# A change to a kernel

A Trainium2 kernel in raw Bass for eight cores. Each change is traced through the code before it is run; then its result is given, and at the end why.

## The inputs

From the reference program:

~~~python
kernel_name = 'mk_sandwich_d1_jaxref_1024_83c07e'
def setup_inputs(seed: int = 0):
    np.random.seed(seed)
    _w = jnp.asarray
    def _L0_attn_setup():
        import jax, jax.numpy as jnp
        import numpy as np
        D_MODEL = 1024
        NUM_HEADS = 16
        WINDOW = 128
        DISP = WINDOW // 2
        SHIFTED = True
        NEG = -9000000000000000.0
        def _create_mask(w):
            m = np.ones((w, w), dtype=np.float32)
            m[:DISP, -DISP:] = 0.0
            m[-DISP:, :DISP] = 0.0
            return jnp.asarray(m)
        key = jax.random.key(seed)
        ks = jax.random.split(key, 5)
        b, s, d = (4, 8192, D_MODEL)
        sc = 1.0 / np.sqrt(d)
        return {'x': jax.random.normal(ks[0], (b, s, d), jnp.float32), 'w_qkv': jax.random.normal(ks[1], (d, 3 * d), jnp.float32) * sc, 'b_qkv': jax.random.normal(ks[2], (3 * d,), jnp.float32) * 0.02, 'w_o': jax.random.normal(ks[3], (d, d), jnp.float32) * sc, 'b_o': jax.random.normal(ks[4], (d,), jnp.float32) * 0.02}
    _L0_attn_in = _L0_attn_setup()
    def _L0_ffn_setup():
        import jax, jax.numpy as jnp
        import numpy as np
        B, S, D = (2, 2048, 1024)
        I = 512
        E = 16
        TOP_K = 2
        def _mlp(x, wg, wu, wd):
            return jnp.einsum('bsi,id->bsd', jax.nn.silu(x @ wg) * (x @ wu), wd)
        key = jax.random.key(seed)
        ks = jax.random.split(key, 10)
        sc_d = 1.0 / np.sqrt(D)
        sc_i = 1.0 / np.sqrt(I)
        return {'x': jax.random.normal(ks[0], (B, S, D), dtype=jnp.float32), 'gate_w': jax.random.normal(ks[1], (D, E), dtype=jnp.float32) * sc_d, 'gate_b': jnp.zeros((E,), dtype=jnp.float32), 'shared_wg': jax.random.normal(ks[2], (D, I), dtype=jnp.float32) * sc_d, 'shared_wu': jax.random.normal(ks[3], (D, I), dtype=jnp.float32) * sc_d, 'shared_wd': jax.random.normal(ks[4], (I, D), dtype=jnp.float32) * sc_i, 'experts_wg': jax.random.normal(ks[5], (E, D, I), dtype=jnp.float32) * sc_d, 'experts_wu': jax.random.normal(ks[6], (E, D, I), dtype=jnp.float32) * sc_d, 'experts_wd': jax.random.normal(ks[7], (E, I, D), dtype=jnp.float32) * sc_i}
    _L0_ffn_in = _L0_ffn_setup()
    _d = {
        "L0_attn_x": _L0_attn_in["x"],
        "L0_attn_w_qkv": _L0_attn_in["w_qkv"],
        "L0_attn_b_qkv": _L0_attn_in["b_qkv"],
        "L0_attn_w_o": _L0_attn_in["w_o"],
        "L0_attn_b_o": _L0_attn_in["b_o"],
        "L0_ffn_gate_w": _L0_ffn_in["gate_w"],
        "L0_ffn_gate_b": _L0_ffn_in["gate_b"],
        "L0_ffn_shared_wg": _L0_ffn_in["shared_wg"],
        "L0_ffn_shared_wu": _L0_ffn_in["shared_wu"],
        "L0_ffn_shared_wd": _L0_ffn_in["shared_wd"],
        "L0_ffn_experts_wg": _L0_ffn_in["experts_wg"],
        "L0_ffn_experts_wu": _L0_ffn_in["experts_wu"],
        "L0_ffn_experts_wd": _L0_ffn_in["experts_wd"],
    }
    _x0 = _d["L0_attn_x"]
    _d["L0_attn_x"] = jax.random.normal(jax.random.fold_in(jax.random.key(seed), 1), (8, 4096, 1024), dtype=_x0.dtype)
    del _x0
    return _d
~~~

## The kernel

This version passes the check below. Parts that the changes do not touch are left out, as marked.

~~~python
from contextlib import ExitStack
import numpy as np
import concourse.bass as bass
import concourse.mybir as mybir
F32 = mybir.dt.float32
HALF = mybir.dt.float16
I32 = mybir.dt.int32
U8 = mybir.dt.uint8
NPHALF = np.float16
AF = mybir.ActivationFunctionType
ALU = mybir.AluOpType
AX = mybir.AxisListType
D = 1024
NE = 16
DI = 512
NQ = 2
ST = 128 * NQ
NSEG = 2 * NQ
NSLOT = 4
NCH = 24
NX = 7
GB = 4
C_REV, C_THR, C_LOW, C_J, C_P = 0, 16, 48, 304, 384
NCF = 385
NJ = 80
NOH = 6
SH_SLOT = (NE + 1) % NSLOT
NYB = 5
def build(ntok):
    nc = bass.Bass("TRN2", target_bir_lowering=False)
    NT = ntok // 128
    NG = NT // NQ
    NTILE = 2 * NT + NE - 1
    NSTEP = NTILE - NSLOT + 1
    NSH = NT
    xh = nc.dram_tensor("x", [ntok, D], F32, kind="ExternalInput")
    wqkv = nc.dram_tensor("wqkv", [D, 3 * D], F32, kind="ExternalInput")
    wo = nc.dram_tensor("wo", [D, D], F32, kind="ExternalInput")
    gatew = nc.dram_tensor("gatew", [D, NE], F32, kind="ExternalInput")
    swg = nc.dram_tensor("swg", [D, DI], F32, kind="ExternalInput")
    swu = nc.dram_tensor("swu", [D, DI], F32, kind="ExternalInput")
    swd = nc.dram_tensor("swd", [DI, D], F32, kind="ExternalInput")
    ewg = nc.dram_tensor("ewg", [NE, D, DI], F32, kind="ExternalInput")
    ewu = nc.dram_tensor("ewu", [NE, D, DI], F32, kind="ExternalInput")
    ewd = nc.dram_tensor("ewd", [NE, DI, D], F32, kind="ExternalInput")
    bqk = nc.dram_tensor("bqk", [128, 16], F32, kind="ExternalInput")
    bvcol = nc.dram_tensor("bvcol", [128, 8], F32, kind="ExternalInput")
    borow = nc.dram_tensor("borow", [1, D], F32, kind="ExternalInput")
    gbrow = nc.dram_tensor("gbrow", [1, NE], F32, kind="ExternalInput")
    consth = nc.dram_tensor("consth", [128, 512], HALF, kind="ExternalInput")
    constf = nc.dram_tensor("constf", [128, NCF], F32, kind="ExternalInput")
    outh = nc.dram_tensor("out", [ntok, D], F32, kind="ExternalOutput")
    x2h = nc.dram_tensor("x2h", [ntok, D], F32)
    z2h = nc.dram_tensor("z2h", [ntok, D], HALF)
    yh = nc.dram_tensor("yh", [NTILE * 128, D], F32)
    scr = nc.dram_tensor("scr", [NE + 1, 128, NCH * 512], HALF)
# ... lines 57 to 60 left out
    ctx_z = ExitStack()
    def sb(name, shape, dt, stack=ctx):
        return stack.enter_context(nc.sbuf_tensor(name, shape, dt))
    def sem(name):
        return ctx.enter_context(nc.semaphore(name))
# ... lines 66 to 79 left out
    bnst = sb("bnst", [128, 2, 6], F32)
    mv = sb("mv", [128, 2, 2], F32)
    mva = sb("mva", [128, 6, 2], F32)
    ngm = sb("ngm", [128, 6], F32)
    rsa = sb("rsa", [128, 4], F32)
    nma = sb("nma", [128, 4], F32)
    epsc = sb("epsc", [128, 1], F32)
    mr4 = sb("mr4", [128, 2], F32)
    rstd4 = sb("rstd4", [128, 2], F32)
    ids = cst[:, 0:128]
    ustr = cst[:, 128:256]
    ones = cst[:, 256:384]
    iota = cst[:, 384:512]
    z2_fm = sb("z2_fm", [128, 8, ntok], HALF, ctx_z)
    ctx_z.close()
    zfm = sb("zfm", [128, 2, D], HALF, ctx_z)
    gs = sb("gs", [128, 2, DI], F32, ctx_z)
    hb = sb("hb", [128, 2, DI], HALF, ctx_z)
    hfm = sb("hfm", [128, 2, DI], HALF, ctx_z)
    ysb = sb("ysb", [128, 3, D], F32, ctx_z)
    x2b = sb("x2b", [128, 3, D], F32, ctx_z)
    acc = sb("acc", [128, 2, D], F32, ctx_z)
    ob = sb("ob", [128, 2, D], F32, ctx_z)
    ctx_z.close()
    sb("z2_room", [128, 8, ntok], HALF)
    wqkv_sb = sb("wqkv_sb", [128, 8, 3 * D], HALF, ctx_a)
    wo_sb = sb("wo_sb", [128, 8, D], HALF, ctx_a)
    xr = sb("xr", [128, NX, D], F32, ctx_a)
    z1_tm = sb("z1_tm", [128, 2, D], HALF, ctx_a)
# ... lines 109 to 112 left out
    of = sb("of", [128, 8, ST], HALF, ctx_a)
# ... lines 114 to 138 left out
    cum = sb("cum", [128, NT + 1, NE], HALF, ctx_a)
    ctx_a.close()
    wslot = sb("wslot", [128, NSLOT, NCH * 1024], U8, ctx_b)
# ... lines 142 to 158 left out
    ej = sb("ej", [128, NJ], F32, ctx_r)
    ej_i = sb("ej_i", [128, NJ], I32, ctx_r)
    chg = sb("chg", [128, NJ], F32, ctx_r)
    ixf = sb("ixf", [128, NJ], F32, ctx_r)
    ctx_r.close()
    ctx_y = ExitStack()
    sb("slot_room", [128, 2, NCH * 1024], U8, ctx_y)
    y1b = sb("y1b", [128, NYB, D], F32, ctx_y)
    y2b = sb("y2b", [128, NYB, D], F32, ctx_y)
    ctx_y.close()
    psa = ctx.enter_context(nc.psum_tensor("PSA", [128, 8, 512], F32))
    PS = psa.ap()
    PSH = psa.ap().bitcast(HALF)
# ... lines 172 to 176 left out
    s_conv0 = sem("s_conv0")
    s_conv1 = sem("s_conv1")
    s_x = [sem(f"s_xld{i}") for i in range(NX)]
    s_x2st = [sem(f"s_x2st{i}") for i in range(4)]
    s_z2st = [sem("s_z2st0"), sem("s_z2st1")]
    s_w0 = [sem(f"s_w0_{i}") for i in range(NSLOT)]
    s_wl = [sem(f"s_wl{i}") for i in range(NSLOT)]
    s_zg = [sem(f"s_zg{i}") for i in range(4)]
    s_cvs = sem("s_cvs")
    s_shw = sem("s_shw")
    s_yst = [sem(f"s_yst{i}") for i in range(3)]
    s_y1 = [sem(f"s_y1_{i}") for i in range(NYB)]
    s_y2 = [sem(f"s_y2_{i}") for i in range(NYB)]
    s_x2l = [sem(f"s_x2l{i}") for i in range(3)]
    s_ost = [sem("s_ost0"), sem("s_ost1")]
    s_tr1 = sem("s_tr1")
    s_qk = sem("s_qk")
    s_v = sem("s_v")
    s_s = sem("s_s")
    s_pt = sem("s_pt")
    s_pva = sem("s_pva")
# ... lines 198 to 204 left out
    s_zt = sem("s_zt")
    s_up = sem("s_up")
    s_ht = sem("s_ht")
    s_dn0 = sem("s_dn0")
    s_dn = sem("s_dn")
    s_su = sem("s_su")
    s_sd = sem("s_sd")
    s_qkev = sem("s_qkev")
    s_exp = sem("s_exp")
    s_of = sem("s_of")
    s_ge = sem("s_ge")
    s_z1 = sem("s_z1")
    s_z1fm = sem("s_z1fm")
    s_vev = sem("s_vev")
# ... lines 219 to 226 left out
    s_o = sem("s_o")
# ... lines 228 to 239 left out
    s_zfm = sem("s_zfm")
    s_h = sem("s_h")
    s_hfm = sem("s_hfm")
    s_yd = sem("s_yd")
    s_sh = sem("s_sh")
    s_fa = sem("s_fa")
    s_fin = sem("s_fin")
    s_var = [sem(f"s_var{i}") for i in range(4)]
    s_rstd = sem("s_rstd")
    s_eps = sem("s_eps")
    s_sel = sem("s_sel")
    wq_r = wqkv.rearrange("(k p) f -> p k f", p=128)
    def kpf(s):
        return s.rearrange("(k p) f -> p k f", p=128)
    def flat(t):
        return t.rearrange("p a b -> p (a b)")
    def rows(dram, t, n):
        return dram[128 * t:128 * (t + n), :].rearrange("(q p) d -> p q d", p=128)
    def n_of(j, ring):
        return j // ring + 1
    def prog_gpsimd(gp):
        gp.memset(epsc[:, :], 1e-5).then_inc(s_eps, 1)
        for h in range(4):
            gp.dma_start(out=wqkv_sb[:, 2 * h:2 * h + 2, :],
                         in_=wq_r[:, 2 * h:2 * h + 2, :]).then_inc(s_wqkv, 16)
        gp.dma_start(out=wo_sb[:, :, :], in_=kpf(wo)).then_inc(s_wo_ld, 16)
        gp.dma_start(out=gatew_sb[:, :, :], in_=kpf(gatew)).then_inc(s_gw, 16)
        gp.memset(bobs[:, :], 0.0)
        gp.memset(esel[:, :], 0.0)
        gp.drain()
        gp.memset(esel[0:1, :], 1.0)
        gp.memset(esel[32:33, :], 1.0).then_inc(s_sel, 1)
        gp.dma_start(out=scr[NE][:, 0:4096].rearrange("p (k f) -> p k f", f=512),
                     in_=kpf(swg)).then_inc(s_cvs, 16)
        gp.dma_start(out=scr[NE][:, 4096:8192].rearrange("p (k f) -> p k f", f=512),
                     in_=kpf(swu)).then_inc(s_cvs, 16)
        gp.dma_start(out=scr[NE][:, 8192:12288].rearrange("p (k f) -> p k f", f=D),
                     in_=kpf(swd)).then_inc(s_cvs, 16)
        for e in range(NE):
            s_conv = s_conv0 if e < NSLOT - 1 else s_conv1
            if e >= 1:
                gp.wait_ge(s_x2, NQ * e)
            gp.dma_start(out=scr[e][:, 0:4096].rearrange("p (k f) -> p k f", f=512),
                         in_=kpf(ewg[e])).then_inc(s_conv, 16)
# ... lines 284 to 287 left out
        for r in range(2):
            gp.wait_ge(s_z2st[r], 16 * (NT // 2))
        gp.wait_ge(s_idx, 1)
        for j in range(NTILE):
            if j >= 4:
                gp.wait_ge(s_zt, j - 3)
            gp.indirect_dma_start(
                out=zt[:, j % 4, :], out_offset=None, in_=z2h[:, :],
                in_offset=bass.IndirectOffsetOnAxis(ap=idx[:, j:j + 1], axis=0)).then_inc(s_zg[j % 4], 16)
        for r in range(3):
            gp.wait_ge(s_yst[r], 16 * n_of(NTILE - 1 - (NTILE - 1 - r) % 3, 3))
        for t in range(NT):
            if t >= NYB:
                gp.wait_ge(s_fa, 2 * (t - NYB + 1))
            gp.indirect_dma_start(
                out=y1b[:, t % NYB, :], out_offset=None, in_=yh[:, :],
                in_offset=bass.IndirectOffsetOnAxis(ap=posi[:, 0, t:t + 1], axis=0)).then_inc(s_y1[t % NYB], 16)
            gp.indirect_dma_start(
                out=y2b[:, t % NYB, :], out_offset=None, in_=yh[:, :],
                in_offset=bass.IndirectOffsetOnAxis(ap=posi[:, 1, t:t + 1], axis=0)).then_inc(s_y2[t % NYB], 16)
    def prog_sync(sp):
        def load_x(t):
            sp.dma_start(out=xr[:, t % NX, :], in_=xh[128 * t:128 * (t + 1), :]
                         ).then_inc(s_x[t % NX], 16)
        load_x(0)
        load_x(1)
        sp.dma_start(out=cst[:, :], in_=consth[:, :]).then_inc(s_cst, 16)
        sp.dma_start(out=bqk_sb[:, :], in_=bqk[:, :]).then_inc(s_cst, 16)
        load_x(2)
        load_x(3)
        sp.dma_start(out=cf[:, :], in_=constf[:, :]).then_inc(s_bias, 16)
        sp.dma_start(out=gbb[:, :], in_=gbrow.ap().broadcast_to([128, NE])).then_inc(s_bias, 16)
        sp.dma_start(out=bvc[:, :], in_=bvcol[:, :]).then_inc(s_bias, 16)
        sp.dma_start(out=bobf[0:1, :], in_=borow[:, :]).then_inc(s_bias, 16)
        sp.dma_start(out=bobf[32:33, :], in_=borow[:, :]).then_inc(s_bias, 16)
        for t in range(4, NX):
            load_x(t)
        for t in range(NT):
            if t == NT - NQ:
                sp.wait_ge(s_cvs, 48)
                sp.wait_ge(s_v, 4 * NG)
                sp.dma_start(out=wslot[:, 0, :].bitcast(HALF), in_=scr[NE]).then_inc(s_shw, 16)
                sp.wait_ge(s_conv0, 16 * 3 * (NSLOT - 1))
                sp.dma_start(out=wslot[:, 1, :].bitcast(HALF), in_=scr[0]).then_inc(s_w0[0], 16)
            sp.wait_ge(s_x2, t + 1)
            sp.dma_start(out=x2h[128 * t:128 * (t + 1), :], in_=xr[:, t % NX, :]
# ... lines 334 to 337 left out
            if t + NX < NT:
                sp.wait_ge(s_x2st[t % 4], 16 * n_of(t, 4))
                load_x(t + NX)
        sp.wait_ge(s_wo, NT)
        for r in range(4):
            sp.wait_ge(s_x2st[r], 16 * (NT // 4))
        sp.dma_start(out=wslot[:, 2, :].bitcast(HALF), in_=scr[1]).then_inc(s_w0[1], 16)
        sp.dma_start(out=wslot[:, 3, :].bitcast(HALF), in_=scr[2]).then_inc(s_w0[2], 16)
        sp.wait_ge(s_su, NSH)
        sp.wait_ge(s_conv1, 16 * 3 * (NE - NSLOT + 1))
        sp.dma_start(out=wslot[:, 0, :].bitcast(HALF), in_=scr[3]).then_inc(s_w0[3], 16)
        sp.wait_ge(s_tbl, 1)
        r_src = sp.alloc_register("r_src")
        r_dst = sp.alloc_register("r_dst")
        r_flag = sp.alloc_register("r_flag")
        for j in range(NSTEP):
            sp.reg_load(r_src, t_src[0:1, j:j + 1])
            sp.reg_load(r_dst, t_slot[0:1, j:j + 1])
            sp.reg_load(r_flag, t_flag[0:1, j:j + 1])
            v_src = sp.snap(r_src, min_val=0, max_val=NE)
            v_dst = sp.snap(r_dst, min_val=0, max_val=NSLOT - 1)
            v_flag = sp.snap(r_flag, min_val=0, max_val=1)
            sp.wait_ge(s_dn, j + 1)
            ld = sp.dma_start(
                out=wslot[:, bass.ds(v_dst, 1), :].rearrange("p a f -> p (a f)").bitcast(HALF),
                in_=scr[bass.ds(v_src, 1)].rearrange("a p f -> (a p) f"),
                cond=(v_flag > 0))
            ld.then_inc(s_wl[j % NSLOT], 16)
            a0 = int(ld.ins.outs[0].regref.split("_")[-1])
            a1 = int(ld.ins.ins[0].regref.split("_")[-1])
            for n in range(a0 - 2, a1 + 1, 2):
                sp.free_register(bass.RegisterHandle(f"SP_tmp_{n}", sp.engine))
            for val in (v_src, v_dst, v_flag):
                sp.free_register(val.val)
        def load_x2(t):
            sp.dma_start(out=x2b[:, t % 3, :], in_=x2h[128 * t:128 * (t + 1), :]
                         ).then_inc(s_x2l[t % 3], 16)
        for t in range(3):
            load_x2(t)
        for t in range(NT):
            sp.wait_ge(s_fin, t + 1)
            sp.dma_start(out=outh[128 * t:128 * (t + 1), :], in_=ob[:, t % 2, :]
                         ).then_inc(s_ost[t % 2], 16)
            if t + 3 < NT:
                load_x2(t + 3)
        sp.wait_ge(s_ost[0], 16 * (NT // 2))
        sp.wait_ge(s_ost[1], 16 * (NT // 2))
    def prog_tensor(pe):
        def mm8(out, lhs, rhs):
            last = None
            for kc in range(8):
                last = pe.matmul(out, lhs(kc), rhs(kc), start=(kc == 0), stop=(kc == 7))
            return last
        def z1_tr(g, q):
            t = NQ * g + q
# ... lines 393 to 418 left out
        def v_half(g, vi):
            q, half = vi // 2, vi % 2
            if vi < 2:
                pe.wait_ge(s_qkev, 16 * g + 14 + 2 * vi)
            else:
                pe.wait_ge(s_vev, 4 * g + vi - 1)
            mm8(PS[:, vi % 2, :], lambda kc: z1_fm[:, kc, 128 * q:128 * q + 128],
                lambda kc: wqkv_sb[:, kc, 2048 + 512 * half:2048 + 512 * half + 512]
                ).then_inc(s_v, 1)
# ... lines 428 to 514 left out
        def gate(g):
            pe.wait_ge(s_yfm, NQ * (g + 1))
            pe.wait_ge(s_x2, NQ * (g + 1))
            if g == 0:
                pe.wait_ge(s_gw, 16)
            for q in range(NQ):
                t = NQ * g + q
                last = mm8(PS[:, 6, NE * q:NE * q + NE],
                           lambda kc: z2_fm[:, kc, 128 * t:128 * t + 128],
                           lambda kc: gatew_sb[:, kc, :])
            last.then_inc(s_gate, 1)
# ... lines 526 to 610 left out
        def shared_up(gi):
            sg, i = gi // 4, gi % 4
            if gi >= 2:
                pe.wait_ge(s_sh, gi - 1)
            for which in range(2):
                base = 8192 * which + 256 * i
                last = mm8(PS[:, 2 + 2 * (gi % 2) + which, :],
                           lambda k: wslot[:, 0, base + 1024 * k:base + 1024 * k + 256].bitcast(HALF),
                           lambda k: z2_fm[:, k, 512 * sg:512 * sg + 512])
            last.then_inc(s_su, 1)
# ... lines 621 to 640 left out
        def z_tr(j):
            pe.wait_ge(s_zg[j % 4], 16 * n_of(j, 4))
            if j >= 1:
                pe.wait_ge(s_zfm, j)
            else:
                pe.wait_ge(s_sh, NSH)
            for c in range(8):
                last = pe.transpose(PSH[:, 0, 128 * c:128 * c + 128],
                                    zt[:, j % 4, 128 * c:128 * c + 128], ids)
            last.then_inc(s_zt, 1)
        def weights_of(j):
            pe.reg_load(r_slot, t_slot[0:1, j:j + 1])
            return pe.snap(r_slot, min_val=0, max_val=NSLOT - 1)
        def chunk(v_slot, i):
            ch = wslot[:, bass.ds(v_slot, 1), 1024 * i:1024 * (i + 1)]
            return ch.rearrange("p a f -> p (a f)").bitcast(HALF)
        def address_of(mm):
            return bass.RegisterHandle(mm.ins.ins[0].regref, pe.engine)
        def up(j, v_slot):
            pe.wait_ge(s_zfm, j + 1)
            if j < NSLOT:
                for s in range(j + 1):
                    pe.wait_ge(s_w0[s], 16)
            else:
                pe.wait_ge(s_wl[(j - NSLOT) % NSLOT], 16 * n_of(j - NSLOT, NSLOT))
            if j >= 2:
                pe.wait_ge(s_h, j - 1)
            b = 2 + 2 * (j % 2)
            first = None
            for k in range(8):
                for which in range(2):
                    mm = pe.matmul(PS[:, b + which, :], zfm[:, j % 2, 128 * k:128 * k + 128],
                                   chunk(v_slot, 8 * which + k), start=(k == 0), stop=(k == 7))
                    first = first or address_of(mm)
                    pe.free_register(address_of(mm))
            mm.then_inc(s_up, 1)
            return first
        def h_tr(j):
            pe.wait_ge(s_h, j + 1)
            if j >= 1:
                pe.wait_ge(s_hfm, j)
            for i in range(4):
                last = pe.transpose(PSH[:, 1, 128 * i:128 * i + 128],
                                    hb[:, j % 2, 128 * i:128 * i + 128], ids)
            last.then_inc(s_ht, 1)
        def down(j, v_slot):
            pe.wait_ge(s_hfm, j + 1)
            if j >= 1:
                pe.wait_ge(s_yd, j)
                pe.wait_ge(s_ya, j)
            else:
                pe.wait_ge(s_idx, 1)
            for half in range(2):
                for i in range(4):
                    mm = pe.matmul(PS[:, 6 + half, :], hfm[:, j % 2, 128 * i:128 * i + 128],
                                   chunk(v_slot, 16 + 2 * i + half), start=(i == 0),
                                   stop=(i == 3))
                    pe.free_register(address_of(mm))
                mm.then_inc(s_dn0 if half == 0 else s_dn, 1)
        def forget(v_slot, first):
            n = int(first.name.split("_")[-1])
            pe.free_register(bass.RegisterHandle(f"PE_tmp_{n - 2}", pe.engine))
            pe.free_register(v_slot.val)
        z_tr(0)
        z_tr(1)
        v_now = weights_of(0)
        first_now = up(0, v_now)
        for j in range(NTILE):
            if j + 1 < NTILE:
                v_next = weights_of(j + 1)
                first_next = up(j + 1, v_next)
            h_tr(j)
            if j + 2 < NTILE:
                z_tr(j + 2)
            down(j, v_now)
            forget(v_now, first_now)
            v_now, first_now = v_next, first_next
        for r in range(NSLOT):
            pe.wait_ge(s_wl[r], 16 * n_of(NSTEP - 1 - (NSTEP - 1 - r) % NSLOT, NSLOT))
        pe.wait_ge(s_h, NTILE)
        pe.wait_ge(s_yd, NTILE)
        pe.wait_ge(s_ya, NTILE)
        for t in range(NT):
            for half in range(2):
                if t >= 2:
                    pe.wait_ge(s_fa, 2 * (t - 2) + half + 1)
                for i in range(4):
                    ch = 1024 * (16 + 2 * i + half)
                    last = pe.matmul(PS[:, 4 + 2 * (t % 2) + half, :],
                                     hss[:, t // 4, i, 128 * (t % 4):128 * (t % 4) + 128],
                                     wslot[:, SH_SLOT, ch:ch + 1024].bitcast(HALF),
                                     start=(i == 0), stop=(i == 3))
                last.then_inc(s_sd, 1)
    def prog_scalar(act):
        def norm(stage, t, rs, nm, src, dst):
            k = 2 * stage + t % 2
            act.wait_ge(s_var[stage], t + 1)
            act.activation(out=rs, in_=mva[:, k, 1:2], func=AF.Ln, bias=epsc[:, 0:1], scale=1.0)
            act.drain()
            act.activation(out=rs, in_=rs, func=AF.Exp, scale=-0.5)
            act.drain()
            act.activation(out=nm, in_=ngm[:, k:k + 1], func=AF.Identity, bias=0.0, scale=rs)
            act.drain()
            return act.activation(out=dst, in_=src, func=AF.Identity, bias=nm, scale=rs)
        def ln1(t):
            if t >= 2:
                act.wait_ge(s_tr1, t - 1)
            norm(0, t, rsa[:, t % 2:t % 2 + 1], nma[:, t % 2:t % 2 + 1],
                 xr[:, t % NX, :], z1_tm[:, t % 2, :]).then_inc(s_z1, 1)
        def ln2(t):
            ps = PS[:, 6:8, :].rearrange("p a b -> p (a b)")
            norm(1, t, rsa[:, 2 + t % 2:3 + t % 2], nma[:, 2 + t % 2:3 + t % 2], ps, ps
                 ).then_inc(s_t2, 1)
        def ln3(t):
            if t >= 2:
                act.wait_ge(s_z2st[t % 2], 16 * (t // 2))
                act.wait_ge(s_tr2, t - 1)
            norm(2, t, rstd3[:, t:t + 1], nmr3[:, t:t + 1], xr[:, t % NX, :], z2_tm[:, t % 2, :]
                 ).then_inc(s_z2, 1)
        def copy(out, src):
            return act.activation(out=out, in_=src, func=AF.Identity, bias=0.0, scale=1.0)
        def z1_evac(t):
            act.wait_ge(s_tr1, t + 1)
            if t % 2 == 0 and t >= 2:
                act.wait_ge(s_v, 2 * t)
            copy(z1_fm[:, :, 128 * (t % 2):128 * (t % 2) + 128],
                 PSH[:, 4, :].rearrange("p (a c) -> p a c", c=128)).then_inc(s_z1fm, 1)
        def z2_evac(t):
            act.wait_ge(s_tr2, t + 1)
            copy(z2_fm[:, :, 128 * t:128 * t + 128],
                 PSH[:, 4, :].rearrange("p (a c) -> p a c", c=128)).then_inc(s_yfm, 1)
        def qk_evac(g, c):
            act.wait_ge(s_qk, 8 * g + c + 1)
            if g >= 1:
                act.wait_ge(s_s, 4 * (g - 1) + c // 2 + 1)
            act.activation(out=qf[:, c, :], in_=PS[:, c % 2, 0:ST], func=AF.Identity,
                           bias=bqk8[:, c:c + 1], scale=0.125).then_inc(s_qkev, 1)
            act.activation(out=kf[:, c, :], in_=PS[:, c % 2, ST:2 * ST], func=AF.Identity,
                           bias=bqk_sb[:, 8 + c:9 + c], scale=1.0).then_inc(s_qkev, 1)
        def v_evac(g, vi):
            act.wait_ge(s_v, 4 * g + vi + 1)
            if g >= 1:
                act.wait_ge(s_pv, 4 * g)
            copy(vt[:, vi // 2, 512 * (vi % 2):512 * (vi % 2) + 512], PS[:, vi % 2, :]
                 ).then_inc(s_vev, 1)
        def exps(g, p):
            act.wait_ge(s_sub, 4 * g + p + 1)
            if 4 * g + p >= 2:
                act.wait_ge(s_pt, 4 * g + p - 1)
            act.activation(out=psb[:, p % 2, :], in_=sm[:, p % 2, :],
                           func=AF.Exp).then_inc(s_exp, 1)
        def o_evac(g, p):
            act.wait_ge(s_pv, 4 * g + p + 1)
            if g >= 1:
                act.wait_ge(s_wo, NQ * g)
            copy(of[:, 2 * p:2 * p + 2, :], PS[:, 5, :].rearrange("p (a c) -> p a c", c=ST)
                 ).then_inc(s_of, 1)
        def logits(g):
            n = g // GB
            q0 = NQ * (g % GB)
            act.wait_ge(s_gate, g + 1)
            if n >= 2:
                act.wait_ge(s_glb, n - 1)
            copy(glr[:, n % 2, q0:q0 + NQ, :],
                 PS[:, 6, 0:NQ * NE].rearrange("p (q e) -> p q e", e=NE)).then_inc(s_gl, 1)
        def gate_exp(n):
            act.wait_ge(s_glb, n + 1)
            act.activation(out=ge[:, :, :], in_=gl[:, :, :], func=AF.Exp,
                           scale=-1.0).then_inc(s_ge, 1)
        act.wait_ge(s_eps, 1)
        ln1(0)
# ... lines 812 to 885 left out
        for gi in range(NSH):
# ... lines 887 to 890 left out
            act.activation(out=hss[:, gi // 4, gi % 4, :], in_=PS[:, 2 + 2 * (gi % 2), :],
                           func=AF.Silu).then_inc(s_sgs, 1)
        def silu(j):
            act.wait_ge(s_up, j + 1)
            if j >= 2:
                act.wait_ge(s_h, j - 1)
            act.activation(out=gs[:, j % 2, :], in_=PS[:, 2 + 2 * (j % 2), :],
                           func=AF.Silu).then_inc(s_gs, 1)
        silu(0)
        for j in range(NTILE):
            if j + 1 < NTILE:
                silu(j + 1)
            act.wait_ge(s_dn, j + 1)
            if j >= 3:
                act.wait_ge(s_yst[j % 3], 16 * n_of(j - 3, 3))
            act.activation(out=ysb[:, j % 3, 512:1024], in_=PS[:, 7, :], func=AF.Identity,
                           bias=0.0, scale=1.0).then_inc(s_ya, 1)
            act.wait_ge(s_yd, j + 1)
            act.wait_ge(s_ya, j + 1)
            act.dma_start(out=yh[128 * j:128 * (j + 1), :], in_=ysb[:, j % 3, :]
                          ).then_inc(s_yst[j % 3], 16)
        def norm3(t):
            act.wait_ge(s_x2l[t % 3], 16 * n_of(t, 3))
            if t >= 2:
                act.wait_ge(s_o, t - 1)
            act.activation(out=acc[:, t % 2, :], in_=x2b[:, t % 3, :], func=AF.Identity,
                           bias=nmr3[:, t:t + 1], scale=rstd3[:, t:t + 1]).then_inc(s_z2f, 1)
        def norm4(t):
            rs = rstd4[:, t % 2:t % 2 + 1]
            act.wait_ge(s_var[3], t + 1)
            act.activation(out=rs, in_=mv[:, t % 2, 1:2], func=AF.Ln, bias=epsc[:, 0:1], scale=1.0)
            act.drain()
            act.activation(out=rs, in_=rs, func=AF.Exp, scale=-0.5).then_inc(s_rstd, 1)
            act.wait_ge(s_rstd, t + 1)
            if t >= 2:
                act.wait_ge(s_fin, t - 1)
                act.wait_ge(s_ost[t % 2], 16 * (t // 2))
            act.activation(out=mr4[:, t % 2:t % 2 + 1], in_=mv[:, t % 2, 0:1], func=AF.Identity,
                           bias=0.0, scale=rs)
            act.activation(out=ob[:, t % 2, :], in_=acc[:, t % 2, :], func=AF.Identity,
                           bias=0.0, scale=rs).then_inc(s_o, 1)
        norm3(0)
        for t in range(NT):
            if t + 1 < NT:
                norm3(t + 1)
            norm4(t)
    def prog_vector(v):
        def stats(dst, src):
            v.drain()
            v.bn_stats(bnst[:, 0, :], src[:, 0:512])
            v.bn_stats(bnst[:, 1, :], src[:, 512:1024])
            v.drain()
            return v.bn_aggr(dst, flat(bnst.ap()))
        def norm_stats(stage, t, src):
            k = 2 * stage + t % 2
            stats(mva[:, k, :], src)
            v.drain()
            v.tensor_scalar(out=ngm[:, k:k + 1], in0=mva[:, k, 0:1], scalar1=-1.0, scalar2=None,
                            op0=ALU.mult, op1=ALU.bypass).then_inc(s_var[stage], 1)
        def stats1(t):
            if t >= 2:
                v.wait_ge(s_z1, t - 1)
            v.wait_ge(s_x[t % NX], 16 * n_of(t, NX))
            norm_stats(0, t, xr[:, t % NX, :])
        def stats2(t):
            v.wait_ge(s_wo, t + 1)
            norm_stats(1, t, PS[:, 6:8, :].rearrange("p a b -> p (a b)"))
        def x2_add(t):
            v.wait_ge(s_t2, t + 1)
            x = xr[:, t % NX, :]
            v.tensor_tensor(out=x, in0=PS[:, 6:8, :].rearrange("p a b -> p (a b)"), in1=x,
                            op=ALU.add).then_inc(s_x2, 1)
        def stats3(t):
            if t >= 2:
                v.wait_ge(s_z2, t - 1)
            norm_stats(2, t, xr[:, t % NX, :])
        def sub_max(g, p):
            sc = PS[:, 2 + p % 2, :].rearrange("p (s t) -> p s t", t=64)
            v.wait_ge(s_s, 4 * g + p + 1)
            v.tensor_reduce(mx[:, p % 2, :], sc, axis=AX.X, op=ALU.max)
            v.drain()
            if 4 * g + p >= 2:
                v.wait_ge(s_exp, 4 * g + p - 1)
            v.tensor_tensor(out=sm[:, p % 2, :].rearrange("p (s t) -> p s t", t=64), in0=sc,
                            in1=mx[:, p % 2, :].unsqueeze(2).broadcast_to([128, 8, 64]),
                            op=ALU.subtract).then_inc(s_sub, 1)
        def normalise(g, p):
            pr = psb[:, p % 2, :].rearrange("p (s t) -> p s t", t=64)
            v.wait_ge(s_exp, 4 * g + p + 1)
            v.drain()
            v.tensor_reduce(ssum[:, :], pr, axis=AX.X, op=ALU.add)
            v.drain()
            v.reciprocal(rr[:, :], ssum[:, :])
            v.drain()
            v.tensor_tensor(out=pr, in0=pr, in1=rr[:, :].unsqueeze(2).broadcast_to([128, 8, 64]),
                            op=ALU.mult).then_inc(s_p, 1)
        def pt_evac(g, p):
            v.wait_ge(s_pt, 4 * g + p + 1)
            if 4 * g + p >= 2:
                v.wait_ge(s_pv, 4 * g + p - 1)
            v.tensor_copy(pts[:, p % 2, :], PSH[:, 4, 0:512]).then_inc(s_ptev, 1)
        nt = GB * NQ
        def over_q(col):
            return col.unsqueeze(2).broadcast_to([128, nt, NE])
# ... lines 995 to 1007 left out
        def gating_bias(n):
            v.wait_ge(s_gl, GB * (n + 1))
            v.drain()
            v.tensor_tensor(out=gl[:, :, :], in0=glr[:, n % 2, :, :],
                            in1=gbb[:, :].unsqueeze(1).broadcast_to([128, nt, NE]),
                            op=ALU.add).then_inc(s_glb, 1)
        def gating_first(n):
            o1 = oh1[:, nt * n:nt * (n + 1), :]
            v.wait_ge(s_ge, n + 1)
            v.tensor_scalar(out=ge[:, :, :], in0=ge[:, :, :], scalar1=1.0, scalar2=None,
                            op0=ALU.add, op1=ALU.bypass)
            v.drain()
            v.reciprocal(gl[:, :, :], ge[:, :, :])
            v.drain()
            first_best(o1, m1)
            v.scalar_tensor_tensor(out=gl[:, :, :], in0=o1, scalar=-2.0, in1=gl[:, :, :],
                                   op0=ALU.mult, op1=ALU.add)
            v.drain()
# ... lines 1026 to 1038 left out
        def gating_count(n):
            for t in range(nt * n, nt * (n + 1)):
                last = v.tensor_tensor(out=cum[:, t + 1, :], in0=cum[:, t, :], in1=cnt[:, t, :],
                                       op=ALU.add)
                if t + 1 < nt * (n + 1):
                    v.drain()
            last.then_inc(s_cnt, 1)
# ... lines 1046 to 1048 left out
        v.tensor_scalar(out=bqk8[:, :], in0=bqk_sb[:, 0:8], scalar1=0.125, scalar2=None,
                        op0=ALU.mult, op1=ALU.bypass).then_inc(s_bq8, 1)
        v.memset(cum[:, 0, :], 0.0)
        stats1(2)
# ... lines 1053 to 1056 left out
        for i in range(NG + 1):
# ... lines 1058 to 1093 left out
            if i == 0:
# ... lines 1095 to 1104 left out
                v.tensor_tensor(out=bobs[32:33, :], in0=bobf[32:33, :], in1=bobs[32:33, :],
                                op=ALU.subtract).then_inc(s_bob, 1)
            n = (i - 1) // GB - 1
            if n >= 0:
# ... lines 1109 to 1181 left out
        v.tensor_tensor(out=t_flag[:, 0:NJ - 1], in0=chg[:, 0:NJ - 1], in1=ixf[:, 0:NJ - 1],
                        op=ALU.mult).then_inc(s_tbl, 1)
        def one_hot(i):
            k, t, r = i // NT, i % NT, i % NOH
# ... lines 1186 to 1196 left out
        def shared_gate_up(gi):
            h = hss[:, gi // 4, gi % 4, :]
            v.wait_ge(s_sgs, gi + 1)
            v.tensor_tensor(out=h, in0=h, in1=PS[:, 3 + 2 * (gi % 2), :],
                            op=ALU.mult).then_inc(s_sh, 1)
        for gi in range(NSH):
            if 3 * gi < 2 * NT:
                for i in range(3 * gi, min(3 * gi + 3, 2 * NT)):
                    one_hot(i)
            elif 3 * gi < 2 * NT + 3:
# ... lines 1207 to 1210 left out
                v.tensor_tensor(out=idx[:, :], in0=PS[:, 6, 0:NJ], in1=ixf[:, :],
                                op=ALU.add).then_inc(s_idx, 1)
            shared_gate_up(gi)
        def z_evac(j):
            v.wait_ge(s_zt, j + 1)
            if j >= 2:
                v.wait_ge(s_up, j - 1)
            v.tensor_copy(zfm[:, j % 2, :], PSH[:, 0, 0:D]).then_inc(s_zfm, 1)
        def gate_up(j):
            v.wait_ge(s_gs, j + 1)
            if j >= 2:
                v.wait_ge(s_ht, j - 1)
            v.tensor_tensor(out=hb[:, j % 2, :], in0=gs[:, j % 2, :],
                            in1=PS[:, 3 + 2 * (j % 2), :], op=ALU.mult).then_inc(s_h, 1)
        def h_evac(j):
            v.wait_ge(s_ht, j + 1)
            if j >= 2:
                v.wait_ge(s_dn, j - 1)
            v.tensor_copy(hfm[:, j % 2, :], PSH[:, 1, 0:DI]).then_inc(s_hfm, 1)
        def y_evac(j):
            v.wait_ge(s_dn0, j + 1)
            if j >= 3:
                v.wait_ge(s_yst[j % 3], 16 * n_of(j - 3, 3))
            v.tensor_copy(ysb[:, j % 3, 0:512], PS[:, 6, :]).then_inc(s_yd, 1)
        z_evac(0)
        z_evac(1)
        gate_up(0)
        for j in range(NTILE):
            h_evac(j)
            if j + 1 < NTILE:
                gate_up(j + 1)
            if j + 2 < NTILE:
                z_evac(j + 2)
            y_evac(j)
        def combine(t):
            a = acc[:, t % 2, :]
            v.wait_ge(s_z2f, t + 1)
            v.wait_ge(s_y1[t % NYB], 16 * n_of(t, NYB))
            v.scalar_tensor_tensor(out=a, in0=y1b[:, t % NYB, :], scalar=gw1[:, t:t + 1], in1=a,
                                   op0=ALU.mult, op1=ALU.add)
            v.drain()
            v.wait_ge(s_y2[t % NYB], 16 * n_of(t, NYB))
            v.scalar_tensor_tensor(out=a, in0=y2b[:, t % NYB, :], scalar=gw2[:, t:t + 1], in1=a,
                                   op0=ALU.mult, op1=ALU.add)
            v.drain()
            for half in range(2):
                v.wait_ge(s_sd, 2 * t + half + 1)
                v.tensor_tensor(out=acc[:, t % 2, 512 * half:512 * half + 512],
                                in0=PS[:, 4 + 2 * (t % 2) + half, :],
                                in1=acc[:, t % 2, 512 * half:512 * half + 512],
                                op=ALU.add).then_inc(s_fa, 1)
            if t >= 2:
                v.wait_ge(s_o, t - 1)
            stats(mv[:, t % 2, :], a).then_inc(s_var[3], 1)
        def finish(t):
            v.wait_ge(s_o, t + 1)
            v.scalar_tensor_tensor(out=ob[:, t % 2, :], in0=ob[:, t % 2, :],
                                   scalar=mr4[:, t % 2:t % 2 + 1], in1=x2b[:, t % 3, :],
                                   op0=ALU.subtract, op1=ALU.add).then_inc(s_fin, 1)
        for t in range(NT):
            combine(t)
            if t >= 1:
                finish(t - 1)
        finish(NT - 1)
    with nc.Block() as block:
        block.sync(prog_sync)
        block.gpsimd(prog_gpsimd)
        block.tensor(prog_tensor)
        block.scalar(prog_scalar)
        block.vector(prog_vector)
# ... lines 1281 to 1329 left out
    B, S, Dm = x.shape
# ... lines 1331 to 1348 left out
~~~

## The check

Each version is built for the chip and then run in the instruction-level simulator with its race detector on. The run must end, and the outputs must be finite and agree with the reference within bounds. A version can fail by a data race, a semaphore race, a deadlock, NaN or inf, wrong values, a read of memory that it has not written, or a refusal by the build. The simulator fills memory that was never written with NaN and refuses most reads of bytes that still belong to an earlier tile. The race detector takes semaphore waits and drains, with what follows from them, as order. Queue order serves between TensorE's matmuls and transposes, except in the row-tile case below; on another engine it does not order a compute instruction's write after an earlier compute instruction's read, whatever the distance. It also counts as data races, when nothing orders them, two engines on one PSUM bank and 32-partition quadrant, reads included; two matmuls from different row tiles of one tiling mode into one bank and quadrant; and two Pool instructions in which different Q7 cores both read or both write the same 16 partitions, the cores being counted from each operand's start partition. A wait on an engine's compute instruction covers its earlier compute instructions. Most reads of SBUF or PSUM bytes last written under another tensor's name are refused, padding included.

## Change 1, to the kernel above

~~~diff
--- before.py
+++ after.py
@@ -26,6 +26,8 @@
 NOH = 6
 SH_SLOT = (NE + 1) % NSLOT
 NYB = 5
+NXB = 6
+NOB = 3
 def build(ntok):
     nc = bass.Bass("TRN2", target_bir_lowering=False)
     NT = ntok // 128
@@ -84,8 +86,8 @@
     rsa = sb("rsa", [128, 4], F32)
     nma = sb("nma", [128, 4], F32)
     epsc = sb("epsc", [128, 1], F32)
-    mr4 = sb("mr4", [128, 2], F32)
-    rstd4 = sb("rstd4", [128, 2], F32)
+    st4 = sb("st4", [128, 6], F32)
+    nm4, rstd4, nmr4 = st4[:, 0:2], st4[:, 2:4], st4[:, 4:6]
     ids = cst[:, 0:128]
     ustr = cst[:, 128:256]
     ones = cst[:, 256:384]
@@ -97,9 +99,7 @@
     hb = sb("hb", [128, 2, DI], HALF, ctx_z)
     hfm = sb("hfm", [128, 2, DI], HALF, ctx_z)
     ysb = sb("ysb", [128, 3, D], F32, ctx_z)
-    x2b = sb("x2b", [128, 3, D], F32, ctx_z)
-    acc = sb("acc", [128, 2, D], F32, ctx_z)
-    ob = sb("ob", [128, 2, D], F32, ctx_z)
+    x2b = sb("x2b", [128, NXB, D], F32, ctx_z)
     ctx_z.close()
     sb("z2_room", [128, 8, ntok], HALF)
     wqkv_sb = sb("wqkv_sb", [128, 8, 3 * D], HALF, ctx_a)
@@ -162,7 +162,9 @@
     ixf = sb("ixf", [128, NJ], F32, ctx_r)
     ctx_r.close()
     ctx_y = ExitStack()
-    sb("slot_room", [128, 2, NCH * 1024], U8, ctx_y)
+    acc = sb("acc", [128, NOB, D], F32, ctx_y)
+    ob = sb("ob", [128, NOB, D], F32, ctx_y)
+    sb("slot_room", [128, NCH * 1024], U8, ctx_y)
     y1b = sb("y1b", [128, NYB, D], F32, ctx_y)
     y2b = sb("y2b", [128, NYB, D], F32, ctx_y)
     ctx_y.close()
@@ -180,15 +182,16 @@
     s_x2st = [sem(f"s_x2st{i}") for i in range(4)]
     s_z2st = [sem("s_z2st0"), sem("s_z2st1")]
     s_w0 = [sem(f"s_w0_{i}") for i in range(NSLOT)]
-    s_wl = [sem(f"s_wl{i}") for i in range(NSLOT)]
+    s_wg = [sem(f"s_wg{i}") for i in range(NSLOT)]
+    s_wd = [sem(f"s_wd{i}") for i in range(NSLOT)]
     s_zg = [sem(f"s_zg{i}") for i in range(4)]
     s_cvs = sem("s_cvs")
     s_shw = sem("s_shw")
     s_yst = [sem(f"s_yst{i}") for i in range(3)]
     s_y1 = [sem(f"s_y1_{i}") for i in range(NYB)]
     s_y2 = [sem(f"s_y2_{i}") for i in range(NYB)]
-    s_x2l = [sem(f"s_x2l{i}") for i in range(3)]
-    s_ost = [sem("s_ost0"), sem("s_ost1")]
+    s_x2l = [sem(f"s_x2l{i}") for i in range(NXB)]
+    s_ost = [sem(f"s_ost{i}") for i in range(NOB)]
     s_tr1 = sem("s_tr1")
     s_qk = sem("s_qk")
     s_v = sem("s_v")
@@ -209,6 +212,7 @@
     s_dn = sem("s_dn")
     s_su = sem("s_su")
     s_sd = sem("s_sd")
+    s_fin = sem("s_fin")
     s_qkev = sem("s_qkev")
     s_exp = sem("s_exp")
     s_of = sem("s_of")
@@ -243,9 +247,7 @@
     s_yd = sem("s_yd")
     s_sh = sem("s_sh")
     s_fa = sem("s_fa")
-    s_fin = sem("s_fin")
     s_var = [sem(f"s_var{i}") for i in range(4)]
-    s_rstd = sem("s_rstd")
     s_eps = sem("s_eps")
     s_sel = sem("s_sel")
     wq_r = wqkv.rearrange("(k p) f -> p k f", p=128)
@@ -296,15 +298,23 @@
                 in_offset=bass.IndirectOffsetOnAxis(ap=idx[:, j:j + 1], axis=0)).then_inc(s_zg[j % 4], 16)
         for r in range(3):
             gp.wait_ge(s_yst[r], 16 * n_of(NTILE - 1 - (NTILE - 1 - r) % 3, 3))
-        for t in range(NT):
-            if t >= NYB:
-                gp.wait_ge(s_fa, 2 * (t - NYB + 1))
+        def fetch(t):
             gp.indirect_dma_start(
                 out=y1b[:, t % NYB, :], out_offset=None, in_=yh[:, :],
                 in_offset=bass.IndirectOffsetOnAxis(ap=posi[:, 0, t:t + 1], axis=0)).then_inc(s_y1[t % NYB], 16)
             gp.indirect_dma_start(
                 out=y2b[:, t % NYB, :], out_offset=None, in_=yh[:, :],
                 in_offset=bass.IndirectOffsetOnAxis(ap=posi[:, 1, t:t + 1], axis=0)).then_inc(s_y2[t % NYB], 16)
+        for t in range(NYB):
+            fetch(t)
+        for t in range(NT):
+            if t + NYB < NT:
+                gp.wait_ge(s_fa, t + 1)
+                fetch(t + NYB)
+            gp.wait_ge(s_o, t + 1)
+            gp.wait_ge(s_x2l[t % NXB], 16 * n_of(t, NXB))
+            gp.tensor_tensor(out=ob[:, t % NOB, :], in0=ob[:, t % NOB, :], in1=x2b[:, t % NXB, :],
+                             op=ALU.add).then_inc(s_fin, 1)
     def prog_sync(sp):
         def load_x(t):
             sp.dma_start(out=xr[:, t % NX, :], in_=xh[128 * t:128 * (t + 1), :]
@@ -350,38 +360,44 @@
         r_src = sp.alloc_register("r_src")
         r_dst = sp.alloc_register("r_dst")
         r_flag = sp.alloc_register("r_flag")
-        for j in range(NSTEP):
+        def reload(j, lo, hi):
             sp.reg_load(r_src, t_src[0:1, j:j + 1])
             sp.reg_load(r_dst, t_slot[0:1, j:j + 1])
             sp.reg_load(r_flag, t_flag[0:1, j:j + 1])
             v_src = sp.snap(r_src, min_val=0, max_val=NE)
             v_dst = sp.snap(r_dst, min_val=0, max_val=NSLOT - 1)
             v_flag = sp.snap(r_flag, min_val=0, max_val=1)
-            sp.wait_ge(s_dn, j + 1)
             ld = sp.dma_start(
-                out=wslot[:, bass.ds(v_dst, 1), :].rearrange("p a f -> p (a f)").bitcast(HALF),
-                in_=scr[bass.ds(v_src, 1)].rearrange("a p f -> (a p) f"),
+                out=wslot[:, bass.ds(v_dst, 1), 2 * lo:2 * hi].rearrange("p a f -> p (a f)").bitcast(HALF),
+                in_=scr[bass.ds(v_src, 1), :, lo:hi].rearrange("a p f -> (a p) f"),
                 cond=(v_flag > 0))
-            ld.then_inc(s_wl[j % NSLOT], 16)
             a0 = int(ld.ins.outs[0].regref.split("_")[-1])
             a1 = int(ld.ins.ins[0].regref.split("_")[-1])
             for n in range(a0 - 2, a1 + 1, 2):
                 sp.free_register(bass.RegisterHandle(f"SP_tmp_{n}", sp.engine))
             for val in (v_src, v_dst, v_flag):
                 sp.free_register(val.val)
+            return ld
+        for j in range(NSTEP + 1):
+            if j < NSTEP:
+                sp.wait_ge(s_up, j + 1)
+                reload(j, 0, 16 * 512).then_inc(s_wg[j % NSLOT], 16)
+            if j >= 1:
+                sp.wait_ge(s_dn, j)
+                reload(j - 1, 16 * 512, NCH * 512).then_inc(s_wd[(j - 1) % NSLOT], 16)
         def load_x2(t):
-            sp.dma_start(out=x2b[:, t % 3, :], in_=x2h[128 * t:128 * (t + 1), :]
-                         ).then_inc(s_x2l[t % 3], 16)
-        for t in range(3):
+            sp.dma_start(out=x2b[:, t % NXB, :], in_=x2h[128 * t:128 * (t + 1), :]
+                         ).then_inc(s_x2l[t % NXB], 16)
+        for t in range(NXB):
             load_x2(t)
         for t in range(NT):
             sp.wait_ge(s_fin, t + 1)
-            sp.dma_start(out=outh[128 * t:128 * (t + 1), :], in_=ob[:, t % 2, :]
-                         ).then_inc(s_ost[t % 2], 16)
-            if t + 3 < NT:
-                load_x2(t + 3)
-        sp.wait_ge(s_ost[0], 16 * (NT // 2))
-        sp.wait_ge(s_ost[1], 16 * (NT // 2))
+            if t + NXB < NT:
+                load_x2(t + NXB)
+            sp.dma_start(out=outh[128 * t:128 * (t + 1), :], in_=ob[:, t % NOB, :]
+                         ).then_inc(s_ost[t % NOB], 16)
+        for r in range(NOB):
+            sp.wait_ge(s_ost[r], 16 * n_of(NT - 1 - (NT - 1 - r) % NOB, NOB))
     def prog_tensor(pe):
         def mm8(out, lhs, rhs):
             last = None
@@ -656,25 +672,32 @@
             return ch.rearrange("p a f -> p (a f)").bitcast(HALF)
         def address_of(mm):
             return bass.RegisterHandle(mm.ins.ins[0].regref, pe.engine)
-        def up(j, v_slot):
+        def up_first(j, v_slot):
             pe.wait_ge(s_zfm, j + 1)
             if j < NSLOT:
                 for s in range(j + 1):
                     pe.wait_ge(s_w0[s], 16)
             else:
-                pe.wait_ge(s_wl[(j - NSLOT) % NSLOT], 16 * n_of(j - NSLOT, NSLOT))
+                pe.wait_ge(s_wg[(j - NSLOT) % NSLOT], 16 * n_of(j - NSLOT, NSLOT))
             if j >= 2:
                 pe.wait_ge(s_h, j - 1)
-            b = 2 + 2 * (j % 2)
             first = None
-            for k in range(8):
+            for k in range(4):
                 for which in range(2):
-                    mm = pe.matmul(PS[:, b + which, :], zfm[:, j % 2, 128 * k:128 * k + 128],
-                                   chunk(v_slot, 8 * which + k), start=(k == 0), stop=(k == 7))
+                    mm = pe.matmul(PS[:, 2 + 2 * (j % 2) + which, :],
+                                   zfm[:, j % 2, 128 * k:128 * k + 128],
+                                   chunk(v_slot, 8 * which + k), start=(k == 0), stop=False)
                     first = first or address_of(mm)
                     pe.free_register(address_of(mm))
+            return first
+        def up_second(j, v_slot):
+            for k in range(4, 8):
+                for which in range(2):
+                    mm = pe.matmul(PS[:, 2 + 2 * (j % 2) + which, :],
+                                   zfm[:, j % 2, 128 * k:128 * k + 128],
+                                   chunk(v_slot, 8 * which + k), start=False, stop=(k == 7))
+                    pe.free_register(address_of(mm))
             mm.then_inc(s_up, 1)
-            return first
         def h_tr(j):
             pe.wait_ge(s_h, j + 1)
             if j >= 1:
@@ -685,6 +708,8 @@
             last.then_inc(s_ht, 1)
         def down(j, v_slot):
             pe.wait_ge(s_hfm, j + 1)
+            if j >= NSLOT:
+                pe.wait_ge(s_wd[(j - NSLOT) % NSLOT], 16 * n_of(j - NSLOT, NSLOT))
             if j >= 1:
                 pe.wait_ge(s_yd, j)
                 pe.wait_ge(s_ya, j)
@@ -704,33 +729,37 @@
         z_tr(0)
         z_tr(1)
         v_now = weights_of(0)
-        first_now = up(0, v_now)
+        first_now = up_first(0, v_now)
+        up_second(0, v_now)
         for j in range(NTILE):
             if j + 1 < NTILE:
                 v_next = weights_of(j + 1)
-                first_next = up(j + 1, v_next)
+                first_next = up_first(j + 1, v_next)
             h_tr(j)
+            if j + 1 < NTILE:
+                up_second(j + 1, v_next)
             if j + 2 < NTILE:
                 z_tr(j + 2)
             down(j, v_now)
             forget(v_now, first_now)
             v_now, first_now = v_next, first_next
         for r in range(NSLOT):
-            pe.wait_ge(s_wl[r], 16 * n_of(NSTEP - 1 - (NSTEP - 1 - r) % NSLOT, NSLOT))
+            pe.wait_ge(s_wg[r], 16 * n_of(NSTEP - 1 - (NSTEP - 1 - r) % NSLOT, NSLOT))
+            pe.wait_ge(s_wd[r], 16 * n_of(NSTEP - 1 - (NSTEP - 1 - r) % NSLOT, NSLOT))
         pe.wait_ge(s_h, NTILE)
         pe.wait_ge(s_yd, NTILE)
         pe.wait_ge(s_ya, NTILE)
         for t in range(NT):
+            if t >= 2:
+                pe.wait_ge(s_fa, t - 1)
             for half in range(2):
-                if t >= 2:
-                    pe.wait_ge(s_fa, 2 * (t - 2) + half + 1)
                 for i in range(4):
                     ch = 1024 * (16 + 2 * i + half)
                     last = pe.matmul(PS[:, 4 + 2 * (t % 2) + half, :],
                                      hss[:, t // 4, i, 128 * (t % 4):128 * (t % 4) + 128],
                                      wslot[:, SH_SLOT, ch:ch + 1024].bitcast(HALF),
                                      start=(i == 0), stop=(i == 3))
-                last.then_inc(s_sd, 1)
+            last.then_inc(s_sd, 1)
     def prog_scalar(act):
         def norm(stage, t, rs, nm, src, dst):
             k = 2 * stage + t % 2
@@ -910,25 +939,27 @@
             act.dma_start(out=yh[128 * j:128 * (j + 1), :], in_=ysb[:, j % 3, :]
                           ).then_inc(s_yst[j % 3], 16)
         def norm3(t):
-            act.wait_ge(s_x2l[t % 3], 16 * n_of(t, 3))
-            if t >= 2:
-                act.wait_ge(s_o, t - 1)
-            act.activation(out=acc[:, t % 2, :], in_=x2b[:, t % 3, :], func=AF.Identity,
+            act.wait_ge(s_x2l[t % NXB], 16 * n_of(t, NXB))
+            if t == 0:
+                act.wait_ge(s_dn, NTILE)
+            if t >= NOB:
+                act.wait_ge(s_o, t - NOB + 1)
+            act.activation(out=acc[:, t % NOB, :], in_=x2b[:, t % NXB, :], func=AF.Identity,
                            bias=nmr3[:, t:t + 1], scale=rstd3[:, t:t + 1]).then_inc(s_z2f, 1)
         def norm4(t):
             rs = rstd4[:, t % 2:t % 2 + 1]
+            nm = nmr4[:, t % 2:t % 2 + 1]
             act.wait_ge(s_var[3], t + 1)
             act.activation(out=rs, in_=mv[:, t % 2, 1:2], func=AF.Ln, bias=epsc[:, 0:1], scale=1.0)
             act.drain()
-            act.activation(out=rs, in_=rs, func=AF.Exp, scale=-0.5).then_inc(s_rstd, 1)
-            act.wait_ge(s_rstd, t + 1)
-            if t >= 2:
-                act.wait_ge(s_fin, t - 1)
-                act.wait_ge(s_ost[t % 2], 16 * (t // 2))
-            act.activation(out=mr4[:, t % 2:t % 2 + 1], in_=mv[:, t % 2, 0:1], func=AF.Identity,
-                           bias=0.0, scale=rs)
-            act.activation(out=ob[:, t % 2, :], in_=acc[:, t % 2, :], func=AF.Identity,
-                           bias=0.0, scale=rs).then_inc(s_o, 1)
+            act.activation(out=rs, in_=rs, func=AF.Exp, scale=-0.5)
+            act.drain()
+            act.activation(out=nm, in_=nm4[:, t % 2:t % 2 + 1], func=AF.Identity, bias=0.0, scale=rs)
+            act.drain()
+            if t >= NOB:
+                act.wait_ge(s_ost[t % NOB], 16 * n_of(t - NOB, NOB))
+            act.activation(out=ob[:, t % NOB, :], in_=acc[:, t % NOB, :], func=AF.Identity,
+                           bias=nm, scale=rs).then_inc(s_o, 1)
         norm3(0)
         for t in range(NT):
             if t + 1 < NT:
@@ -1237,13 +1268,13 @@
         gate_up(0)
         for j in range(NTILE):
             h_evac(j)
+            if j + 2 < NTILE:
+                z_evac(j + 2)
             if j + 1 < NTILE:
                 gate_up(j + 1)
-            if j + 2 < NTILE:
-                z_evac(j + 2)
             y_evac(j)
-        def combine(t):
-            a = acc[:, t % 2, :]
+        for t in range(NT):
+            a = acc[:, t % NOB, :]
             v.wait_ge(s_z2f, t + 1)
             v.wait_ge(s_y1[t % NYB], 16 * n_of(t, NYB))
             v.scalar_tensor_tensor(out=a, in0=y1b[:, t % NYB, :], scalar=gw1[:, t:t + 1], in1=a,
@@ -1253,25 +1284,15 @@
             v.scalar_tensor_tensor(out=a, in0=y2b[:, t % NYB, :], scalar=gw2[:, t:t + 1], in1=a,
                                    op0=ALU.mult, op1=ALU.add)
             v.drain()
-            for half in range(2):
-                v.wait_ge(s_sd, 2 * t + half + 1)
-                v.tensor_tensor(out=acc[:, t % 2, 512 * half:512 * half + 512],
-                                in0=PS[:, 4 + 2 * (t % 2) + half, :],
-                                in1=acc[:, t % 2, 512 * half:512 * half + 512],
-                                op=ALU.add).then_inc(s_fa, 1)
+            v.wait_ge(s_sd, t + 1)
+            b = 4 + 2 * (t % 2)
+            v.tensor_tensor(out=a, in0=flat(PS[:, b:b + 2, :]), in1=a, op=ALU.add).then_inc(s_fa, 1)
             if t >= 2:
                 v.wait_ge(s_o, t - 1)
-            stats(mv[:, t % 2, :], a).then_inc(s_var[3], 1)
-        def finish(t):
-            v.wait_ge(s_o, t + 1)
-            v.scalar_tensor_tensor(out=ob[:, t % 2, :], in0=ob[:, t % 2, :],
-                                   scalar=mr4[:, t % 2:t % 2 + 1], in1=x2b[:, t % 3, :],
-                                   op0=ALU.subtract, op1=ALU.add).then_inc(s_fin, 1)
-        for t in range(NT):
-            combine(t)
-            if t >= 1:
-                finish(t - 1)
-        finish(NT - 1)
+            stats(mv[:, t % 2, :], a)
+            v.drain()
+            v.tensor_scalar(out=nm4[:, t % 2:t % 2 + 1], in0=mv[:, t % 2, 0:1], scalar1=-1.0,
+                            scalar2=None, op0=ALU.mult, op1=ALU.bypass).then_inc(s_var[3], 1)
     with nc.Block() as block:
         block.sync(prog_sync)
         block.gpsimd(prog_gpsimd)
~~~

### Trace

1. The hunks in order.
   - Constants NXB=6 and NOB=3.
   - `mr4` and `rstd4` become column views of `st4` [128,6]: `nm4`, `rstd4`, `nmr4`.
   - `x2b` grows from 3 to 6 slots; `acc` and `ob` leave ctx_z.
   - `acc` and `ob` (3 slots each) enter ctx_y ahead of a `slot_room` of one slot.
   - `s_wl` splits into `s_wg` and `s_wd`; `s_x2l` has 6, `s_ost` has 3; `s_rstd` is gone.
   - Pool: `fetch` is primed 5 deep, and Pool does the final `ob + x2b` add with `s_fin`.
   - SP: expert reloads are split at column 8192; the load and store order of the tail changes.
   - PE: `up` is split around `h_tr`; `down` waits on `s_wd`; `s_sd` and `s_fa` become one per tile.
   - ACT: norm3 and norm4 get new rings and a bias form.
   - DVE: `z_evac` moves before `gate_up`; the combine adds two banks at once, then writes `nm4`.

2. Space. With ntok=4096, z2_fm takes 64 KiB per partition. ctx_z now holds zfm 4, gs 4, hb 2, hfm 2, ysb 12, x2b 24 = 48 KiB (52 before), still inside `z2_room`. ctx_y was 48+20+20 = 88 KiB; it is now 12+12+24+20+20 = 88 KiB. The slot size is 24*1024 bytes, so from the same base `acc`+`ob` fill exactly slot 0, `slot_room` covers slot 1 = SH_SLOT (17 % 4), and y1b starts at slot 2 as before. The base itself lies in left-out lines; the old two-slot room shows that it is wslot's.

3. Reload split, bytes. The low half is fp16 columns 0:8192, bytes 0:16384, which is chunks 0..15, those read by `up`. The high half is bytes 16384:24576, chunks 16..23, read by `down`. Can the low half land under a running matmul? `sp.wait_ge(s_up, j + 1)` puts it after up(j), and down(j) reads other bytes. The high half follows `sp.wait_ge(s_dn, j)` for step j-1. Both are ordered.

4. Reload completion. up_first(4) waits `s_wg[0]`>=16 (step 0), and down(4) waits `s_wd[0]`>=16. Tile 40 waits for step 36 at 16*10. Earlier steps were waited for by earlier tiles. Tiles 0..3 wait on `s_w0`, which covers whole slots.
   Can two DMAs share a semaphore in flight? Step j+4's low half needs s_up>=j+5, so up(j+4) has run, and it waited for step j. The high half has the same shape through s_dn. The Trainium skill's DMA page warns that two transfers in flight on one semaphore can satisfy a wait early; here only one is ever open.
   NT=32, NTILE=79, NSTEP=76. The last loads, steps 72..75, are waited for at 16*19 per ring on both sets before the shared down matmuls.

5. SP order. Trip j=0 does low 0; trip 1 does low 1 then high 0; trip 76 does only high 75. Does high j-4 arrive for down(j)? It sits in trip j-3, after s_up>=j-2, which does not depend on down(j). No cycle.
   The temporary-register frees use the distance `a0 - 2 .. a1`. The second half adds a constant offset; PE's `chunk` already pairs a product register with constant offsets under the same n-2 numbering. The builder's naming is otherwise unseen.

6. PE and DVE interleave. PE trip j: up_first(j+1), h_tr(j), up_second(j+1), z_tr(j+2), down(j). DVE trip j: h_evac(j), z_evac(j+2), gate_up(j+1), y_evac(j).
   j=0: up_first(1) needs s_zfm>=2, given before the loop. h_tr(0) needs s_h>=1 from gate_up(0). up_second(1) has no wait. z_tr(2) needs s_zfm>=2. DVE z_evac(2) needs s_zt>=3 and s_up>=1. gate_up(1) needs silu(1), hence s_up>=2, already issued before z_tr(2). down(0) needs s_hfm>=1.
   j=40: up_first(41) needs s_zfm>=42 and s_h>=40, both from earlier DVE trips; z_evac(42) needs s_zt>=43.
   j=77: up_second(78) runs, with no z_tr. j=78: h_tr and down only.
   Every wait has an earlier source, so the moved `z_evac` does not deadlock.

7. Does the split accumulation lose its partial sum? up(j) uses banks 2,3 or 4,5; h_tr between the halves writes bank 1. The PSUM rule clears bits per bank and quadrant, so bank 1's clear leaves the open groups alone. up_first(j) waits s_h>=j-1, so gate_up(j-2), and behind it silu(j-2), has left the banks.

8. Shared down. Each tile's two banks carry one `s_sd`, attached to the second half's last matmul. t=0 uses banks 4,5 and t=1 uses 6,7; t=2 waits s_fa>=1, the DVE add of t=0. Before t=0, s_h, s_yd and s_ya at NTILE empty banks 2..7. The DVE add has one PSUM input and one SBUF input, 1024 wide over two banks, like the existing x2_add.

9. `acc` over slot 0. norm3(0) has `act.wait_ge(s_dn, NTILE)`, after all expert matmuls. Reloads of steps 0..74 were waited for by tiles up to 78 before that point. Step 75 is waited for only later on PE: could it write slot 0? Its destination comes from t_slot, and it moves data only with `cond=(v_flag > 0)`. Fifteen changes of expert and SH_SLOT=1 suggest that a live step 75 is the shared load into slot 1; otherwise it is skipped. A skipped transfer writes nothing. The table-building lines are left out, so this is the least firm point. The shared matmuls read slot 1 only, which no new name covers.

10. `acc` ring of 3. norm3(3), issued before norm4(2), waits s_o>=1, which norm4(0) gave, and norm4(0) followed s_var of tile 0, after all DVE use of acc[0]. norm3(31) waits s_o>=29. Ordered, without a cycle.

11. norm4. `nm4` = -mean, nm = -mean*rstd, ob = acc*rstd + nm, then + x2b: algebraically the old result. Ln, Exp and nm are separated by drains. At t=2, rs[0] is rewritten after ob(0) read it: do only queue order and distance separate them? norm4(1)'s drains stand between. The same drains serve nmr4. DVE rewrites mv[0] and nm4[0] at t=2 after s_o>=1, so ACT has read them. `stats`, then `v.drain()`, then the tensor_scalar carrying s_var cover the mv write. st4's columns are disjoint bytes, each written before its first read.

12. Pool add. Both inputs and the output are SBUF and start at partition 0, so each core stays on its own partitions. It waits s_o>=t+1 and the x2b load. Does ACT overwrite ob[0] at t=3 too early? It waits s_ost[0]>=16; that store followed s_fin>=1, the Pool add. The removed s_fin wait on ACT is thereby implied.

13. x2b reload. load_x2(6) follows s_fin>=1, and that add followed s_o>=1, after norm3(0)'s read on ACT. Both readers of slot 0 are done, and both waited for its previous load, so s_x2l is safe. The first loads overwrite old z2_fm bytes after s_su>=NSH, when shared_up has finished reading.

14. Gathers. fetch(5) waits s_fa>=1, after both DVE reads of tile 0's y buffers. Trip t=27 is the first with no fetch, matching 32-5. Pool's s_o wait at t depends on DVE tile t, whose gathers were issued earlier. Final store counts: r=0 is 11, r=1 is 11, r=2 is 10, total 32.

15. Semaphores change by +4, +3, +1, -1 = +7.

16. Weighing: no fault was established. The riskiest new access is ACT writing `acc` into slot 0; `act.wait_ge(s_dn, NTILE)`, with PE's own waits on s_wg and s_wd, closes it for every transfer that moves data there. The remaining doubts are step 75 if the detector counts a skipped transfer, and the temporary-register numbering. The forecast is a pass.

Verdict before the run: it passes the check (chance of passing: 81 in 100).

### Result

The version passed the check. It also gave the right result on a Trainium2 chip.

## Why change 1 passed

A near version was refused by the build:

~~~text
AssertionError: ran out of SBUF while allocating tensor cum (dt.float16[128, 33, 16]); need 1056B, have 1024B (base=228320, top=229344)
  line 1365, in kernel: nc = build(S)
  line 140, in build: cum = sb("cum", [128, NT + 1, NE], HALF, ctx_a)
  line 65, in sb: return stack.enter_context(nc.sbuf_tensor(name, shape, dt))
~~~

From that version to this one:

~~~diff
--- before.py
+++ after.py
@@ -87,7 +87,6 @@
     nma = sb("nma", [128, 4], F32)
     epsc = sb("epsc", [128, 1], F32)
-    nm4 = sb("nm4", [128, 2], F32)
-    nmr4 = sb("nmr4", [128, 2], F32)
-    rstd4 = sb("rstd4", [128, 2], F32)
+    st4 = sb("st4", [128, 6], F32)
+    nm4, rstd4, nmr4 = st4[:, 0:2], st4[:, 2:4], st4[:, 4:6]
     ids = cst[:, 0:128]
     ustr = cst[:, 128:256]
@@ -746,4 +745,5 @@
             v_now, first_now = v_next, first_next
         for r in range(NSLOT):
+            pe.wait_ge(s_wg[r], 16 * n_of(NSTEP - 1 - (NSTEP - 1 - r) % NSLOT, NSLOT))
             pe.wait_ge(s_wd[r], 16 * n_of(NSTEP - 1 - (NSTEP - 1 - r) % NSLOT, NSLOT))
         pe.wait_ge(s_h, NTILE)
~~~

The place that could most easily break is SBUF space, at `cum`. The near version's message says `cum` needs 1056B (33 × 16 × 2) and has 1024B (229344 − 228320), so it is 32 bytes short.

The differing lines that allocate are the small statistics tensors. The near version had three, `nm4`, `rstd4` and `nmr4`, each [128, 2] F32 and 8 bytes. This version has one `st4` of [128, 6], 24 bytes, with the three names as column views.

Without padding both versions would take 24 bytes here and be refused alike, so each tensor takes more than its own bytes. The kernel before the change fitted with two such tensors, so the third cost at least the 32 missing bytes, which agrees with rounding each tensor up to 32. Then the near version spent 96 bytes and the kernel before the change 64, which left `cum` about 1056 (likely an exact fit). `st4` takes 32, leaving about 1088. These totals are inferred from the message.

The rule is from the message: a tensor that does not fit is refused at build. `st4 = sb("st4", [128, 6], F32)` is the line that prevents it. The added `s_wg` wait is emitted later in `build` than the allocation that stopped the near version, so the near run says nothing about it.

In the running program, the shared `acc`/slot-0 bytes are ordered, for reload steps 0 to 74, by ACT's wait for `s_dn` at NTILE (the last trip of its expert loop already waits for that count) together with PE's waits on `s_wg` and `s_wd`.

The trace in hindsight. The forecast was right. Steps 3 to 14, on ordering, decided it, and their counts recompute.

Step 2 totalled ctx_z and ctx_y only: it did not look at `cum` in ctx_a or at the number of small tensors, where the near version failed by 32 bytes. So the tightest space limit was never closed.

Step 5 (temporary-register naming) and step 9 (step 75's destination) rested on unseen builder behaviour and left-out table lines. The pass shows that neither made a fault on the check's inputs, though not where step 75 went; the right chip result adds only that this run was right.

To carry over. When a change adds or splits small persistent SBUF tensors in a nearly full kernel, count tensors after per-tensor padding and check the peak of every stack above them, not only of the stacks whose large buffers moved.
